# A change to a kernel

A Trainium2 kernel in raw Bass. Each change is traced through the code before it is run; then its result is given, and at the end why.

## The inputs

From the reference program:

~~~python
kernel_name = 'mk_seq_preln_d1_jaxref_r8_d2fe36'
~~~

The reference program's inputs, by name, type and shape:

~~~text
L0_attn_x: float32 [32, 256, 128]
L0_attn_norm_weight: float32 [128]
L0_attn_w_qkv: float32 [3072, 128]
L0_attn_w_out: float32 [128, 1024]
L0_attn_persist_mem: float32 [16, 4, 64]
L0_ffn_wf: float32 [128, 128]
L0_ffn_uf: float32 [128, 128]
L0_ffn_bf: float32 [128]
L0_ffn_wi: float32 [128, 128]
L0_ffn_ui: float32 [128, 128]
L0_ffn_bi: float32 [128]
L0_ffn_wc: float32 [128, 128]
L0_ffn_uc: float32 [128, 128]
L0_ffn_bc: float32 [128]
L0_ffn_wo: float32 [128, 128]
L0_ffn_uo: float32 [128, 128]
L0_ffn_bo: float32 [128]
L0_ffn_in_c: float32 [128]
~~~

## The kernel

This version passes the check below. Parts that the changes do not touch are left out, as marked.

~~~python
import concourse.bass as bass
from concourse import mybir
from contextlib import ExitStack
NB, NT, D = 32, 256, 128
NH, DH, NPM = 16, 64, 4
DI = NH * DH
P = 128
NPAIR = NH // 2
QT = NT // P
NKEY = NT + NPM
NEND = NKEY - 2 * P
Q1 = P - NPM
QE = NT - NEND
SCOL = NT + (NT - Q1)
CHUNKS = [(0, 0, 0), (1, Q1, NT)]
SW0 = P + NPM
WS = 64.0
RS = 256.0
LOWEST = -3e38
EPS_LN = 1e-5
EPS_RMS = 1.1920928955078125e-07
GATES = 3
CONSTS_F32 = [("ident", P), ("cos", 2 * NT), ("sin", 2 * NT), ("ones_sum", 4 * 32), ("ones_end", 2 * P),
              ("sel_shift_end", NH * NEND)]
CONSTS_CAST = [("sel_shift", NH), ("ident", P), ("mask_q", SW0 + NKEY), ("mask_end", NH * NEND),
               ("sel_pair", NPAIR * P)]
def const_slices(consts):
    at, out = 0, {}
    for name, n in consts:
        out[name] = (at, at + n)
        at += n
    return out, at
def wait(eng, sem, count):
    if isinstance(count, int) and count <= 0:
        return
    eng.wait_ge(sem, count)
def build(nc, x, x_last, w_qkv_t, w_out_t, norm_w, pm_k, pm_v, ffn_w, ffn_b, bo_row, consts_f32, consts_cast,
          out):
    f32, f16, bf16 = mybir.dt.float32, mybir.dt.float16, mybir.dt.bfloat16
    ALU = mybir.AluOpType
    ACT = mybir.ActivationFunctionType
    AX = mybir.AxisListType
    C32, _ = const_slices(CONSTS_F32)
    CS, NCONST = const_slices(CONSTS_CAST)
    ctx = ExitStack()
    with ctx:
        def sb(name, shape, dt):
            return ctx.enter_context(nc.sbuf_tensor(name, shape, dt))
        def sem(name):
            return ctx.enter_context(nc.semaphore(name))
# ... lines 51 to 66 left out
        cos = sb("cos", [P, 2 * NT], f32)
        sin = sb("sin", [P, 2 * NT], f32)
        ident_f = sb("ident_f", [P, P], f32)
        ident_b = sb("ident_b", [P, P], bf16)
        mask_q = sb("mask_q", [P, SW0 + NKEY], bf16)
        mask_end = sb("mask_end", [P, NH * NEND], bf16)
        sel_pair = sb("sel_pair", [P, NPAIR, P], f16)
        ones_sum = sb("ones_sum", [P, 4, 32], f32)
        ones_end = sb("ones_end", [P, 2, P], f32)
        bias_raw = sb("bias_raw", [P, 4], f32)
        bias_half = sb("bias_half", [P, 2], f32)
        nw = sb("nw", [P, 1], f32)
        bo_sb = sb("bo_sb", [1, D], f32)
        bo_one = sb("bo_one", [1, P], f32)
        pmk_raw = sb("pmk_raw", [P, NPAIR * NPM], f32)
        sh = sb("sh", [P, QT + 1, 6], f32)
        sh_mv = sb("sh_mv", [P, QT + 1, 2], f32)
        sh_u = sb("sh_u", [P, QT + 1], f32)
        sh_r = sb("sh_r", [P, QT + 1], f32)
        expo = sb("expo", [P, QT + 1], f32)
        gate_col = sb("gate_col", [P, NPAIR], f32)
        eps = sb("eps", [P, QT + 1], f32)
        one_e2 = sb("one_e2", [P, QT + 1], f32)
        e1_e2 = sb("e1_e2", [P, QT + 1], f32)
        carry = sb("carry", [P, NH + 3], f32)
        xn0 = sb("xn0", [P, (QT + 1) * D], f32)
        rope_a = sb("rope_a", [P, 4, 2 * NT], f32)
        rope_b = sb("rope_b", [P, 2, 2 * NT], f32)
        qk = sb("qk", [P, NH, 2 * NKEY], f32)
        k_end = sb("k_end", [P, 2, NPAIR * NEND], f32)
        qk_h = sb("qk_h", [P, NPAIR, 2 * NKEY], f16)
        v_sb = sb("v_sb", [P, 2, DI], f32)
        v_end = sb("v_end", [NPAIR * NEND, DI], f32)
        top = sb("top", [P, 2, QT, 2, 64], f32)
        masked = sb("masked", [P, 2, SW0 + NKEY], bf16)
        prob = sb("prob", [P, 4, 2, SCOL], f32)
        prob_add = sb("prob_add", [P, 4, 2, NT - Q1], f32)
        prob_end = sb("prob_end", [NPAIR * NEND, 2, NPAIR, NEND], f32)
        prob_end_sum = sb("prob_end_sum", [NPAIR * NEND, 2, NEND], f32)
        raw = sb("raw", [P, NPAIR, NT], f32)
        linv = sb("linv", [P, NT], f32)
        linv_hi = sb("linv_hi", [P, NT], f16)
        linv_lo = sb("linv_lo", [P, NT], f16)
        sx = sb("sx", [P, QT, 6], f32)
        sx_mv = sb("sx_mv", [P, QT, 2], f32)
        sx_b = sb("sx_b", [P, QT], f32)
        sx_r = sb("sx_r", [P, QT], f32)
        xn = sb("xn", [P, QT * D], f32)
        xt_hi = sb("xt_hi", [P, NT], f16)
        xt_lo = sb("xt_lo", [P, NT], f16)
        th = sb("th", [P, GATES, NT], f32)
        ga = sb("ga", [P, NT], f32)
        gb = sb("gb", [P, NT], f32)
        c2 = sb("c2", [P, NT], f32)
        c_hi = sb("c_hi", [P, NT], f16)
        c_lo = sb("c_lo", [P, NT], f16)
        cf = sb("cf", [P, QT * D], f32)
        v_end_dram = nc.dram_tensor("v_end_scratch", [P, DI], f32, kind="Internal").ap()
        bank = [ctx.enter_context(nc.psum_tensor(f"bank{i}", [P, 512], f32)) for i in range(8)]
        ps_proj = [bank[0], bank[1]]
        ps_st = [bank[2], bank[3]]
        ps_sm = bank[4]
        ps_pv = bank[5]
        ps_sum = bank[6]
        ps_misc = bank[7]
        S = {n: sem(n) for n in (
            "ld_x0 ld_x1 ld_x2 ld_x3 ld_w ld_wv ld_c ld_ident ld_rope ld_ffn ld_small ld_wo v_pm ld_end "
            "casts_act casts_dve casts_pool end_xn end_tr end_hi end_done ve_ready ve_copied ve_stored "
            "h_stats h_rstd h_xn h_tr h_hi_done h_lo_done "
            "qk_proj qk_read rope_mul rope_sum hi_done qk_done sm_ready max_done top_done top_tr top_copied "
            "st_ready exp_done causal_done prob_added pv_ready raw_done sum_ready linv_done r_ready norm_done y_ready x1_done "
            "v_ready v_done v_end sx_done sx_rstd xn_ready xt_ready xt_hi_done xt_lo_done gate_ready gate_read state_done "
            "end_exp end_summed k_end_done cf_ready cf_done fin_sum fin_sum_pool fin_tanh fin_out fin_out_pool stored "
            "dve_pro dve_s dve_h dve_b dve_c pool_h pool_b").split()}
        DVE_H, DVE_B, DVE_C, POOL_H = 1, 2, 1, 2
        SHUF = [i ^ 1 for i in range(32)]
        FIN, FIN_DVE_ADD, FIN_DVE_RES = 8, 6, 5
        FIN_ORDER = (0, 1, 6, 2, 3, 7, 4, 5)
        XCH = (0, 1, 4, NB // 2, NB)
        ld_x = [S[f"ld_x{i}"] for i in range(4)]
        x_d = x.rearrange("b (q p) d -> p b q d", p=P)
        out_d = out.rearrange("b (q p) d -> p b q d", p=P)
        def at3(t, b):
            return t[:, b, :] if isinstance(b, int) else t[:, bass.ds(b, 1), :].rearrange("p o n -> p (o n)")
        def at3s(t, b, lo, hi):
            return t[:, b, lo:hi] if isinstance(b, int) else t[:, bass.ds(b, 1), lo:hi].rearrange("p o n -> p (o n)")
        def iterations(eng, body):
            for j in (0, 1, 2):
                body(j, True, True, j >= 1, j >= 2)
            with eng.Fori(3, NB - 1) as j:
                body(j, True, True, True, True)
            body(NB - 1, False, True, True, True)
            body(NB, False, False, True, True)
            body(NB + 1, False, False, False, True)
        OWN = (slice(0, 64), slice(64, 128))
        def fin_add(eng, g):
            v = pre[:, 4 * g:4 * g + 4, :]
            return eng.tensor_tensor(v, v, cf[:, :].unsqueeze(1).to_broadcast([P, 4, QT * D]), ALU.add)
        def fin_res(eng, g):
            o = x_sb[:, 4 * g:4 * g + 4, :]
            return eng.tensor_tensor(o, o, pre[:, 4 * g:4 * g + 4, :], ALU.add)
        def top_bank(j, h):
            return ps_st[1] if h % 2 and (h > 12 or isinstance(j, int) and j == 0) else ps_sm
        block = ctx.enter_context(nc.Block())
        @block.sync
        def _(sp):
            def const_f32(t, name):
                return sp.dma_start(t, consts_f32[:, C32[name][0]:C32[name][1]])
            def load_x(i):
                lo, hi = XCH[i], XCH[i + 1]
                sp.dma_start(x_sb[:, lo:hi, :].rearrange("p b (q d) -> p b q d", q=QT),
                             x_d[:, lo:hi, :, :]).then_inc(ld_x[i], 16)
            sp.dma_start(x_end[:, :], x_last).then_inc(S["ld_end"], 16)
            load_x(0)
            const_f32(ident_f[:, :], "ident").then_inc(S["ld_ident"], 16)
            sp.dma_start(nw[:, :], norm_w).then_inc(S["ld_ident"], 16)
            sp.dma_start(bias_raw[:, :], ffn_b).then_inc(S["ld_ident"], 16)
            const_f32(cos[:, :], "cos").then_inc(S["ld_rope"], 16)
            const_f32(sin[:, :], "sin").then_inc(S["ld_rope"], 16)
            sp.dma_start(c_raw, consts_cast).then_inc(S["ld_c"], 16)
            sp.dma_start(pmk_raw[:, :], pm_k).then_inc(S["ld_small"], 16)
            sp.dma_start(bo_sb[:, :], bo_row).then_inc(S["ld_small"], 16)
            const_f32(ones_sum[:, :, :].rearrange("p c n -> p (c n)"), "ones_sum").then_inc(S["ld_small"], 16)
            const_f32(ones_end[:, :, :].rearrange("p e n -> p (e n)"), "ones_end").then_inc(S["ld_small"], 16)
            const_f32(k_end[:, :, :].rearrange("p e n -> p (e n)"), "sel_shift_end").then_inc(S["ld_small"], 16)
            load_x(1)
            sp.dma_start(f_raw, ffn_w).then_inc(S["ld_ffn"], 16)
            sp.dma_start(wo_sb[:, :, :], w_out_t.rearrange("(c p) d -> p c d", p=P)).then_inc(S["ld_wo"], 16)
            load_x(2)
            load_x(3)
            sp.wait_ge(S["ve_copied"], 2)
            sp.dma_start(v_end_dram, raw[:, 0:4, :].rearrange("p c n -> p (c n)")).then_inc(S["ve_stored"], 16)
            sp.wait_ge(S["ve_stored"], 16)
            def body(j, h, a, b, c):
                if not a:
                    return
                wait(sp, S["pv_ready"], NPAIR * j)
                src = v_end_dram[NEND * j:NEND * j + NEND, :] if isinstance(j, int) else v_end_dram[bass.ds(j * NEND, NEND), :]
                for s in range(NPAIR):
                    sp.dma_start(v_end[s * NEND:(s + 1) * NEND, :], src).then_inc(S["v_end"], 16)
                sp.wait_ge(S["v_done"], 4 * j + 2)
                sp.dma_start(v_sb[0:NPM, 0, :], pm_v).then_inc(S["v_pm"], 16)
            iterations(nc.sync, body)
            for g in (0, 1, 2, 6, 3, 7, 4, 5):
                if g < FIN_DVE_RES:
                    sp.wait_ge(S["fin_out"], g + 1)
                else:
                    sp.wait_ge(S["fin_out_pool"], (6, 7, 5).index(g) + 1)
                sp.dma_start(out_d[:, 4 * g:4 * g + 4, :, :],
                             x_sb[:, 4 * g:4 * g + 4, :].rearrange("p b (q d) -> p b q d", q=QT)).then_inc(S["stored"], 16)
            sp.wait_ge(S["stored"], 16 * FIN)
        @block.gpsimd
        def _(pool):
            G = nc.gpsimd
            G.memset(expo[:, :], -0.5).then_inc(S["casts_pool"], 1)
            G.memset(top[:, :, :, :, :], 0.0).then_inc(S["casts_pool"], 1)
            G.memset(h_hi[:, 0:NPM], 0.0).then_inc(S["casts_pool"], 1)
            G.memset(h_lo[:, 0:NPM], 0.0).then_inc(S["casts_pool"], 1)
            G.memset(bo_one[:, :], WS).then_inc(S["casts_pool"], 1)
            G.memset(eps[:, :], EPS_LN).then_inc(S["casts_pool"], 1)
            G.memset(one_e2[:, :], 1.0 + EPS_RMS).then_inc(S["casts_pool"], 1)
            G.memset(e1_e2[:, :], EPS_LN * EPS_RMS).then_inc(S["casts_pool"], 1)
            def factors(n, count, base):
                v, u = sh_mv[:, 0:n, 1], sh_u[:, 0:n]
                pool.wait_ge(S["h_stats"], count)
                G.tensor_tensor(u, v, one_e2[:, 0:n], ALU.mult).then_inc(S["pool_h"], 1)
                pool.wait_ge(S["pool_h"], base + 1)
                G.tensor_tensor(u, u, e1_e2[:, 0:n], ALU.add).then_inc(S["pool_h"], 1)
                pool.wait_ge(S["pool_h"], base + 2)
                G.tensor_tensor(sh_r[:, 0:n], u, expo[:, 0:n], ALU.pow).then_inc(S["h_rstd"], 1)
            pool.wait_ge(S["casts_pool"], 8)
            factors(QT + 1, 1, 0)
            pool.wait_ge(S["ld_rope"], 32)
            def causal(bj, s):
                pool.wait_ge(S["exp_done"], NH * bj + 2 * s + 2)
                G.tensor_tensor(gate_col[:, s:s + 1], expo[:, 0:1], expo[:, 0:1], ALU.mult)
                c0 = prob[:, s % 4, :, 0:P]
                c1 = prob[:, s % 4, :, NT:NT + P]
                G.affine_select(out=c0, in_=c0, compare_op=ALU.is_ge, fill=0.0, base=NPM,
                                pattern=[[0, 2], [1, P]], channel_multiplier=-1)
                G.affine_select(out=c1, in_=c1, compare_op=ALU.is_ge, fill=0.0, base=0,
                                pattern=[[0, 2], [1, P]], channel_multiplier=-1).then_inc(S["causal_done"], 1)
            def body(j, h, a, b, c):
                bj, cj = j - 1, j - 2
                for s in range(NPAIR):
                    if a:
                        pool.wait_ge(S["qk_read"], NPAIR * j + s + 1)
                        G.tensor_tensor(rope_b[:, s % 2, :], rope_b[:, s % 2, :], sin[:, :], ALU.mult).then_inc(S["rope_mul"], 1)
                    if b:
                        causal(bj, s)
                    if a:
                        pool.wait_ge(S["rope_mul"], NPAIR * j + s + 1)
                        G.tensor_tensor(rope_a[:, s % 4, :], rope_a[:, s % 4, :], rope_b[:, s % 2, :],
                                        ALU.add).then_inc(S["rope_sum"], 1)
                    if h and s == 3:
                        factors(QT, j + 2, POOL_H * (j + 1))
                    if c and s == 2:
                        pool.wait_ge(S["sx_done"], cj + 1)
                        G.tensor_tensor(sx_b[:, :], sx_mv[:, :, 1], eps[:, 0:QT], ALU.add).then_inc(S["pool_b"], 1)
                        pool.wait_ge(S["pool_b"], cj + 1)
                        G.tensor_tensor(sx_r[:, :], sx_b[:, :], expo[:, 0:QT], ALU.pow).then_inc(S["sx_rstd"], 1)
            iterations(nc.gpsimd, body)
            pool.wait_ge(S["cf_done"], 1)
            for g in range(FIN_DVE_ADD, FIN):
                fin_add(G, g).then_inc(S["fin_sum_pool"], 1)
            pool.wait_ge(S["x1_done"], NB)
            for g in (6, 7, 5):
                pool.wait_ge(S["fin_tanh"], FIN_ORDER.index(g) + 1)
                fin_res(G, g).then_inc(S["fin_out_pool"], 1)
        @block.scalar
        def _(act):
            A = nc.scalar
            act.dma_start(w_raw[:, 0:2 * DI], w_qkv_t[:, 0:2 * DI]).then_inc(S["ld_w"], 16)
            act.dma_start(w_raw[:, 2 * DI:3 * DI], w_qkv_t[:, 2 * DI:3 * DI]).then_inc(S["ld_wv"], 16)
            def cast(ins):
                ins.then_inc(S["casts_act"], 1)
            act.wait_ge(S["ld_ident"], 48)
            cast(A.activation(bias_half[:, :], bias_raw[:, 0:2], ACT.Copy, scale=0.5))
            act.wait_ge(S["ld_w"], 16)
            cast(A.activation(w_hi[:, 0:2 * DI], w_raw[:, 0:2 * DI], ACT.Copy, scale=WS))
            def h_high(count, read=0):
                act.wait_ge(S["h_tr"], count)
                wait(act, S["v_ready"], read)
                A.activation(h_hi[:, NPM:NKEY], ps_st[0][:, 0:NT], ACT.Copy, scale=nw[:, :]).then_inc(S["h_hi_done"], 1)
            h_high(1)
            act.wait_ge(S["end_tr"], 1)
            A.activation(h_end[:, 0, :], ps_sum[:, 0:P], ACT.Copy, scale=nw[:, :]).then_inc(S["end_hi"], 1)
            act.wait_ge(S["ld_wv"], 16)
            cast(A.activation(w_hi[:, 2 * DI:3 * DI], w_raw[:, 2 * DI:3 * DI], ACT.Copy, scale=WS))
            act.wait_ge(S["ld_c"], 16)
            def const(name):
                return c_raw[:, CS[name][0]:CS[name][1]]
            cast(A.copy(qk[:, :, NT:NT + NKEY], const("sel_shift").unsqueeze(2).to_broadcast([P, NH, NKEY])))
            cast(A.copy(ident_b[:, :], const("ident")))
            cast(A.copy(mask_q[:, :], const("mask_q")))
            act.wait_ge(S["ld_small"], 80)
            act.wait_ge(S["casts_act"], 4)
            pk = pmk_raw[:, :].rearrange("p (c n) -> p c n", c=NPAIR)
# ... lines 305 to 307 left out
            def late_casts():
                cast(A.copy(mask_end[:, :], const("mask_end")))
                cast(A.copy(sel_pair[:, :, :].rearrange("p c n -> p (c n)"), const("sel_pair")))
                act.wait_ge(S["ld_ffn"], 16)
                fr = f_raw.rearrange("p (g n) -> p g n", g=8)
                cast(A.activation(f_hi[:, 0:4, :], fr[:, 0:4, :], ACT.Copy, scale=WS))
                cast(A.activation(f_hi[:, 4:8, :], fr[:, 4:8, :], ACT.Copy, scale=WS / 2))
            def end_values():
                for u in range(2):
                    act.wait_ge(S["ve_ready"], u + 1)
                    A.activation(raw[:, 2 * u:2 * u + 2, :].rearrange("p c n -> p (c n)"), bank[6 + u][:, :], ACT.Copy,
                                 scale=1.0 / WS).then_inc(S["ve_copied"], 1)
            def hi(j, s):
                act.wait_ge(S["rope_sum"], NPAIR * j + s + 1)
                wait(act, S["sm_ready"], NH * (j - 1) + 2 * s + 2)
                A.activation(qk_h[:, s, :].rearrange("p (u n) -> p u n", u=2)[:, :, 0:NT],
                             rope_a[:, s % 4, :].rearrange("p (u n) -> p u n", u=2), ACT.Copy).then_inc(S["hi_done"], 1)
            def full(j, s):
                wait(act, S["st_ready"], NH * (j - 1) + 2 * s + 2)
                if isinstance(j, int) and j == 0 and s == 0:
                    act.wait_ge(S["casts_act"], 9)
                for e in range(2):
                    h, own = 2 * s + e, OWN[e]
                    ins = A.activation(qk[own, h, 0:2 * (NT + NPM)].rearrange("p (u n) -> p u n", u=2)[:, :, 0:NT],
                                       rope_a[own, s % 4, :].rearrange("p (u n) -> p u n", u=2), ACT.Copy)
                ins.then_inc(S["qk_done"], 1)
            def exp(bj, h):
                s = h // 2
                act.wait_ge(S["st_ready"], NH * bj + h + 1)
                if h % 2 == 0:
                    wait(act, S["sum_ready"], 4 * bj + (s - 4) // 2 + 1)
                if h == 2:
                    wait(act, S["pv_ready"], NPAIR * bj)
                    wait(act, S["end_summed"], bj)
                    A.activation(prob_end[:, :, :, :].rearrange("p e s q -> p (e s q)"),
                                 ps_st[0][0:NPAIR * NEND, SCOL:SCOL + NH * NEND], ACT.Exp).then_inc(S["end_exp"], 1)
                A.activation(prob[:, s % 4, h % 2, :], ps_st[h % 2][:, 0:SCOL], ACT.Exp).then_inc(S["exp_done"], 1)
            def spread_top(j, half, parities):
                act.wait_ge(S["top_tr"], 2 * j + half + 1)
                wait(act, S["st_ready"], NH * (j - 1) + NH // 2 * (half + 1))
                o = (ps_misc, ps_sm)[half]
                for e in parities:
                    h0, h1 = NH // 2 * half + e, NH // 2 * (half + 1)
                    ins = A.activation(qk[OWN[1 - e], h0:h1:2, 0:NT],
                                       o[OWN[1 - e], 0:NT].unsqueeze(1).to_broadcast([64, NPAIR // 2, NT]), ACT.Copy)
                if parities[-1] == 1:
                    ins.then_inc(S["top_copied"], 1)
            def raw_copy(bj, s):
                act.wait_ge(S["pv_ready"], NPAIR * bj + s + 1)
                if s == 0:
                    wait(act, S["y_ready"], bj)
                if isinstance(bj, int) and bj == 0 and s == 0:
                    act.wait_ge(S["ve_stored"], 16)
                A.activation(raw[:, s, :], ps_pv[:, 0:NT], ACT.Copy, scale=1.0 / RS).then_inc(S["raw_done"], 1)
            def body(j, h, a, b, c):
                bj, cj = j - 1, j - 2
                for s in range(NPAIR):
                    if a and s == 7:
                        hi(j, s - 1)
                    if b:
                        exp(bj, 2 * s)
                        exp(bj, 2 * s + 1)
                    if c and s == 4:
                        act.wait_ge(S["xt_ready"], cj + 1)
                        wait(act, S["gate_ready"], 2 * cj)
                        A.activation(xt_hi[:, :], ps_misc[:, 0:NT], ACT.Copy).then_inc(S["xt_hi_done"], 1)
                    if a and 1 <= s < 7:
                        hi(j, s - 1)
                    if a and s >= 1:
                        full(j, s - 1)
                    if isinstance(j, int) and j == 0 and s == 4:
                        end_values()
                        late_casts()
                    if c and s == 5:
                        act.wait_ge(S["gate_ready"], 2 * cj + 1)
                        wait(act, S["state_done"], cj)
                        A.activation(th[:, 0, :], ps_misc[:, 0:NT], ACT.Tanh, bias=bias_half[:, 0:1],
                                     scale=0.5 / WS)
                        A.activation(th[:, 1, :], ps_misc[:, NT:2 * NT], ACT.Tanh, bias=bias_half[:, 1:2],
                                     scale=0.5 / WS).then_inc(S["gate_read"], 1)
                        act.wait_ge(S["gate_ready"], 2 * cj + 2)
                        A.activation(th[:, 2, :], ps_proj[0][:, 0:NT], ACT.Tanh, bias=bias_raw[:, 2:3],
                                     scale=1.0 / WS)
                        A.activation(at3(pre, cj), ps_proj[0][:, NT:2 * NT], ACT.Copy).then_inc(S["gate_read"], 1)
                    if b and s >= 1:
                        raw_copy(bj, s - 1)
                    if a and s >= 6:
                        spread_top(j, 0, (s - 6,))
                if a:
                    def value_copy(n):
                        act.wait_ge(S["v_ready"], 4 * j + n + 1)
                        if n == 0:
                            wait(act, S["pv_ready"], NPAIR * j)
                        A.activation(v_sb[:, n // 2, (n % 2) * 512:(n % 2) * 512 + 512], ps_proj[n % 2][:, :], ACT.Copy,
                                     scale=1.0 / WS).then_inc(S["v_done"], 1)
                    hi(j, NPAIR - 1)
                    value_copy(0)
                if b:
                    raw_copy(bj, NPAIR - 1)
                if a:
                    for n in range(1, 4):
                        value_copy(n)
                if h:
                    h_high(j + 2, 4 * j + 4)
                if a:
                    full(j, NPAIR - 1)
                    act.wait_ge(S["qk_done"], NPAIR * j + NPAIR)
                    wait(act, S["st_ready"], NH * (j - 1) + 3)
                    for e in range(2):
                        ins = A.activation(k_end[OWN[e], e, :].rearrange("p (s n) -> p s n", s=NPAIR),
                                           qk[OWN[e], e::2, NKEY + QE:NKEY + NT], ACT.Copy)
                    ins.then_inc(S["k_end_done"], 1)
                    spread_top(j, 1, (0, 1))
# ... lines 421 to 434 left out
        def _(dve):
            V = nc.vector
            chain = [0]
            def link(ins):
                chain[0] += 1
                ins.then_inc(S["dve_pro"], 1)
                dve.wait_ge(S["dve_pro"], chain[0])
            def moments(src, mv, n):
                for q in range(n):
                    last = V.bn_aggr(mv[:, q, :], src[:, q, :])
                return last
            def normalise(q, src):
                return V.tensor_scalar(xn0[:, q * D:(q + 1) * D], src, sh_mv[:, q, 0:1], sh_r[:, q:q + 1],
                                       ALU.subtract, ALU.mult)
            def h_low(count):
                dve.wait_ge(S["h_hi_done"], count)
                V.scalar_tensor_tensor(h_lo[:, NPM:NKEY], ps_st[0][:, 0:NT], nw[:, :], h_hi[:, NPM:NKEY],
                                       ALU.mult, ALU.subtract).then_inc(S["h_lo_done"], 1)
            dve.wait_ge(S["ld_end"], 16)
            V.bn_stats(sh[:, QT, :], x_end[:, :])
            dve.wait_ge(ld_x[0], 16)
# ... lines 456 to 465 left out
            V.scalar_tensor_tensor(w_lo[:, 0:2 * DI], w_raw[:, 0:2 * DI], WS, w_hi[:, 0:2 * DI], ALU.mult,
                                   ALU.subtract).then_inc(S["casts_dve"], 1)
            dve.wait_ge(S["ld_rope"], 32)
            def end_low():
                dve.wait_ge(S["end_hi"], 1)
                V.scalar_tensor_tensor(h_end[:, 1, :], ps_sum[:, 0:P], nw[:, :], h_end[:, 0, :],
                                       ALU.mult, ALU.subtract).then_inc(S["end_done"], 1)
                dve.wait_ge(S["casts_act"], 3)
                V.scalar_tensor_tensor(w_lo[:, 2 * DI:3 * DI], w_raw[:, 2 * DI:3 * DI], WS, w_hi[:, 2 * DI:3 * DI],
                                       ALU.mult, ALU.subtract).then_inc(S["casts_dve"], 1)
            def scan_starts():
                dve.wait_ge(S["casts_act"], 13)
                fr = f_raw.rearrange("p (g n) -> p g n", g=8)
                for u, scale in ((0, WS), (4, WS / 2)):
                    V.scalar_tensor_tensor(f_lo[:, u:u + 4, :], fr[:, u:u + 4, :], scale, f_hi[:, u:u + 4, :], ALU.mult,
                                           ALU.subtract).then_inc(S["casts_dve"], 1)
                link(V.memset(c2[:, :], 2.0))
                link(V.tensor_scalar(c2[:, :], c2[:, :], bias_raw[:, 3:4], None, ALU.mult))
                link(V.tensor_copy(c_hi[:, :], c2[:, :]))
                link(V.tensor_tensor(c_lo[:, :], c2[:, :], c_hi[:, :], ALU.subtract))
            def body(j, h, a, b, c):
                bj, cj = j - 1, j - 2
                kh, kb, kc = [0], [0], [0]
                def carry_wait(column):
                    V.tensor_tensor(carry[:, column:column + 1], expo[:, 0:1], expo[:, 0:1], ALU.mult)
                def link_h(ins):
                    kh[0] += 1
                    ins.then_inc(S["dve_h"], 1)
                    dve.wait_ge(S["dve_h"], DVE_H * j + kh[0])
                def link_b(ins):
                    kb[0] += 1
                    ins.then_inc(S["dve_b"], 1)
                    dve.wait_ge(S["dve_b"], DVE_B * bj + kb[0])
                def link_c(ins):
                    kc[0] += 1
                    ins.then_inc(S["dve_c"], 1)
                    dve.wait_ge(S["dve_c"], DVE_C * cj + kc[0])
                def maxima(h):
                    dve.wait_ge(S["sm_ready"], NH * j + h + 1)
                    if h in (0, NH // 2):
                        wait(dve, S["top_tr"], 2 * (j - 1) + 1 + h // (NH // 2))
                        if isinstance(j, int) and j == 0:
                            dve.wait_ge(S["casts_pool"], 2)
                    carry_wait(h)
                    for q, c0, n in ((0, 0, SW0), (1, SW0, NKEY)):
                        ins = V.tensor_tensor_reduce(masked[:, h % 2, c0:c0 + n], top_bank(j, h)[:, c0:c0 + n], mask_q[:, c0:c0 + n], 1.0,
                                                     LOWEST, ALU.add, ALU.max, top[:, h // 8, q, 0, h:h + 1])
                    ins.then_inc(S["max_done"], 1)
                def copy_top(half):
                    n = NH // 2
                    dve.wait_ge(S["max_done"], NH * j + n * (half + 1))
                    V.tensor_copy(top[:, half, :, 1, n * half:n * half + n],
                                  top[:, half, :, 0, n * half:n * half + n]).then_inc(S["top_done"], 1)
                def add_chunks(s):
                    dve.wait_ge(S["causal_done"], NPAIR * bj + s + 1)
                    wait(dve, S["sum_ready"], 4 * bj + (s - 4) // 2 + 1)
                    V.tensor_tensor(prob_add[:, s % 4, :, :], prob[:, s % 4, :, Q1:NT], prob[:, s % 4, :, NT:SCOL],
                                    ALU.add).then_inc(S["prob_added"], 1)
                def divide(n):
                    dve.wait_ge(S["r_ready"], 4 * cj + n + 1)
                    if n == 0:
                        dve.wait_ge(S["raw_done"], NPAIR * cj + NPAIR)
                    r = (ps_pv, ps_sum)[n % 2]
                    o = raw[:, 2 * n:2 * n + 2, :].rearrange("p c n -> p (c n)")
                    V.tensor_tensor(o, r[:, :], o, ALU.mult).then_inc(S["norm_done"], 1)
                for s in range(NPAIR):
                    if isinstance(j, int) and j == 0:
                        if s == 1:
                            end_low()
                        if s == 6:
                            scan_starts()
                    if a:
                        if s >= 2 and b:
                            maxima(2 * s - 4)
                        dve.wait_ge(S["qk_proj"], NPAIR * j + s + 1)
                        wait(dve, S["qk_done"], NPAIR * j + s - 3)
                        wait(dve, S["rope_sum"], NPAIR * j + s - 1)
                        V.tensor_tensor(rope_a[:, s % 4, :], ps_proj[s % 2][:, :], cos[:, :], ALU.mult)
                        V.stream_shuffle(rope_b[:, s % 2, :], ps_proj[s % 2][:, :], SHUF).then_inc(S["qk_read"], 1)
                        if s >= 2 and not b:
                            maxima(2 * s - 4)
                    if b and s == 2:
                        dve.wait_ge(S["end_exp"], bj + 1)
                        wait(dve, S["sum_ready"], 4 * bj)
                        V.tensor_reduce(prob_end_sum[:, :, :], prob_end[:, :, :, :].rearrange("p e s q -> p e q s"), AX.X,
                                        ALU.add).then_inc(S["end_summed"], 1)
                    if c and s <= 1:
                        divide(2 * s)
                        divide(2 * s + 1)
                    if a and s >= 2:
                        maxima(2 * s - 3)
                    if c and s == 3:
                        dve.wait_ge(S["sx_rstd"], cj + 1)
                        wait(dve, S["xt_ready"], cj)
                        for q in range(QT):
                            last = V.tensor_scalar(xn[:, q * D:(q + 1) * D], at3s(x_sb, cj, q * D, (q + 1) * D),
                                                   sx_mv[:, q, 0:1], sx_r[:, q:q + 1], ALU.subtract, ALU.mult)
                        last.then_inc(S["xn_ready"], 1)
                    if a and s == 5:
                        copy_top(0)
                    if h and s == 0:
                        if isinstance(j, int):
                            for i in range(1, 4):
                                if j == (0 if i == 1 else 2):
# ... lines 570 to 595 left out
                    if c and s == 6:
                        dve.wait_ge(S["gate_read"], 2 * cj + 2)
                        V.scalar_tensor_tensor(ga[:, :], th[:, 0, :], 1.0, c2[:, :], ALU.add, ALU.mult).then_inc(S["dve_s"], 1)
                        V.scalar_tensor_tensor(gb[:, :], th[:, 1, :], 1.0, th[:, 2, :], ALU.add, ALU.mult).then_inc(S["dve_s"], 1)
                    if c and s == 7:
                        dve.wait_ge(S["dve_s"], 4 * cj + 2)
                        V.scalar_tensor_tensor(c2[:, :], ga[:, :], 0.5, gb[:, :], ALU.mult, ALU.add).then_inc(S["dve_s"], 1)
                if a:
                    maxima(12)
# ... lines 605 to 639 left out
        def _(pe):
            T = nc.tensor
            pe.wait_ge(S["ld_ident"], 48)
            def transpose_x(j):
                pe.wait_ge(S["h_xn"], j + 1)
                for q in range(QT):
                    last = T.transpose(ps_st[0][:, q * P:(q + 1) * P], xn0[:, q * D:(q + 1) * D], ident_f[:, :])
                last.then_inc(S["h_tr"], 1)
# ... lines 648 to 650 left out
            SPLIT = [(0, 0), (0, 1), (1, 0)]
            H, W, FW = (h_hi, h_lo), (w_hi, w_lo), (f_hi, f_lo)
            pe.wait_ge(S["casts_dve"], 1)
            def end_values():
                pe.wait_ge(S["end_done"], 1)
                pe.wait_ge(S["casts_dve"], 2)
                for u in range(2):
                    for i, (p, q) in enumerate(SPLIT):
                        last = T.matmul(bank[6 + u][:, :], h_end[:, p, :], W[q][:, 2 * DI + u * 512:2 * DI + u * 512 + 512],
                                        start=(i == 0), stop=(i == 2))
                    last.then_inc(S["ve_ready"], 1)
            def project(j, s):
                if s == 0:
                    pe.wait_ge(S["h_lo_done"], j + 1)
                if s >= 2:
                    pe.wait_ge(S["qk_read"], NPAIR * j + s - 1)
                else:
                    wait(pe, S["v_done"], 4 * j - 1 + s)
                for u in range(2):
                    col = u * DI + s * P
                    for i, (p, q) in enumerate(SPLIT):
                        last = T.matmul(ps_proj[s % 2][:, u * NT:(u + 1) * NT], W[q][:, col:col + P],
                                        H[p][:, NPM:NKEY], start=(i == 0), stop=(i == 2))
                last.then_inc(S["qk_proj"], 1)
            def values(j, n):
                if n < 2:
                    pe.wait_ge(S["qk_read"], NPAIR * j + 7 + n)
                else:
                    pe.wait_ge(S["v_done"], 4 * j + n - 1)
                kc, col = n // 2, 2 * DI + (n % 2) * 512
                for i, (p, q) in enumerate(SPLIT):
                    last = T.matmul(ps_proj[n % 2][:, :], H[p][:, kc * P:kc * P + P], W[q][:, col:col + 512],
                                    start=(i == 0), stop=(i == 2))
                last.then_inc(S["v_ready"], 1)
            def scores_for_max(j, h):
                s, e = h // 2, h % 2
                if e == 0:
                    pe.wait_ge(S["hi_done"], NPAIR * j + s + 1)
                ps = top_bank(j, h)
                two_banks = h > 12 or isinstance(j, int) and j == 0
                wait(pe, S["max_done"], NH * j + h - (1 if two_banks else 0))
                if h == 13:
                    wait(pe, S["exp_done"], NH * (j - 1) + NH)
                if h == 0:
                    wait(pe, S["top_copied"], 2 * j)
                for q, c0, n in ((0, 0, SW0), (1, SW0, NKEY)):
                    last = T.matmul(ps[:, c0:c0 + n], qk_h[OWN[e], s, q * P:(q + 1) * P], qk_h[OWN[e], s, NT:NT + n],
                                    start=True, stop=True)
                last.then_inc(S["sm_ready"], 1)
            def transpose_top(j, half):
                pe.wait_ge(S["top_done"], 2 * j + half + 1)
                if half == 0:
                    wait(pe, S["gate_read"], 2 * (j - 2) + 1)
                o = (ps_misc, ps_sm)[half]
                for q in range(QT):
                    last = T.transpose(o[:, q * P:(q + 1) * P], top[:, half, q, :, :].rearrange("p a b -> p (a b)"),
                                       ident_f[:, :])
                last.then_inc(S["top_tr"], 1)
            def scores_t(bj, h):
                s, e = h // 2, h % 2
                if isinstance(bj, int) and bj == 0 and h == 0:
                    pe.wait_ge(S["ld_small"], 80)
                    pe.wait_ge(S["ld_wo"], 16)
                if h == 0:
                    pe.wait_ge(S["top_copied"], 2 * bj + 1)
                if h == 2:
                    pe.wait_ge(S["top_copied"], 2 * bj + 2)
                if e == 0:
                    pe.wait_ge(S["qk_done"], NPAIR * bj + s + 1)
                wait(pe, S["exp_done"], NH * bj + h - 1)
                ps = ps_st[e]
                for kc, q0, c0 in CHUNKS:
# ... lines 723 to 732 left out
            def attend(bj, s):
                pe.wait_ge(S["causal_done"], NPAIR * bj + s + 1)
                wait(pe, S["raw_done"], NPAIR * bj + s)
                if s == 0:
                    pe.wait_ge(S["v_done"], 4 * bj + 4)
                    pe.wait_ge(S["v_end"], 16 * NPAIR * (bj + 1))
                    pe.wait_ge(S["v_pm"], 16 * (bj + 1))
                    pe.wait_ge(S["end_exp"], bj + 1)
                    wait(pe, S["norm_done"], 4 * bj)
                for kc, q0, c0 in CHUNKS:
                    for e in range(2):
# ... lines 744 to 765 left out
            def spread(bj, n):
                if n == 0:
                    pe.wait_ge(S["linv_done"], bj + 1)
                    pe.wait_ge(S["raw_done"], NPAIR * bj + NPAIR)
                if n >= 2:
                    pe.wait_ge(S["norm_done"], 4 * bj + n - 1)
                r = (ps_pv, ps_sum)[n % 2]
                for u in range(2):
                    T.matmul(r[:, u * NT:(u + 1) * NT], sel_pair[:, 2 * n + u, :], linv_hi[:, :], start=True, stop=False)
                    last = T.matmul(r[:, u * NT:(u + 1) * NT], sel_pair[:, 2 * n + u, :], linv_lo[:, :],
                                    start=False, stop=True)
                last.then_inc(S["r_ready"], 1)
            def project_out(bj, n, b):
                pe.wait_ge(S["norm_done"], 4 * bj + n + 1)
                if n == 0 and b:
                    pe.wait_ge(S["top_copied"], 2 * (bj + 1) + 1)
                for s in (2 * n, 2 * n + 1):
                    for q in range(QT):
                        last = T.matmul(ps_misc[:, q * D:(q + 1) * D], raw[:, s, q * P:(q + 1) * P], wo_sb[:, s, :],
                                        start=(s == 0 and q == 0), stop=(s == NPAIR - 1 and q == QT - 1),
                                        skip_group_check=True)
                if n == 3:
                    last.then_inc(S["y_ready"], 1)
            def transpose_xn(cj):
                pe.wait_ge(S["xn_ready"], cj + 1)
                for q in range(QT):
                    last = T.transpose(ps_misc[:, q * P:(q + 1) * P], xn[:, q * D:(q + 1) * D], ident_f[:, :])
                last.then_inc(S["xt_ready"], 1)
            def gates(j, cj, a):
                pe.wait_ge(S["xt_lo_done"], cj + 1)
                wait(pe, S["state_done"], cj)
                X, C = (xt_hi, xt_lo), (c_hi, c_lo)
                if a:
                    pe.wait_ge(S["qk_read"], NPAIR * j + 5)
                for g in range(GATES):
                    o = (ps_misc, ps_proj[0])[g // 2][:, (g % 2) * NT:(g % 2) * NT + NT]
# ... lines 802 to 812 left out
            def body(j, h, a, b, c):
                bj, cj = j - 1, j - 2
                for s in range(NPAIR):
                    if a and s >= 2 and b:
                        scores_for_max(j, 2 * s - 4)
                    if a:
                        if c and s == 6:
                            pe.wait_ge(S["gate_read"], 2 * cj + 2)
                        project(j, s)
                    if c and s == 4:
                        transpose_xn(cj)
                    if isinstance(j, int) and j == 0 and s == 3:
                        end_values()
                    if a and s >= 2 and not b:
                        scores_for_max(j, 2 * s - 4)
                    if c and s == 1:
                        spread(cj, 0)
                        spread(cj, 1)
                    if b:
                        scores_t(bj, 2 * s)
                    if c and s == 1:
                        project_out(cj, 0, b)
                        spread(cj, 2)
                    if a and s >= 2:
                        scores_for_max(j, 2 * s - 3)
                    if b:
                        scores_t(bj, 2 * s + 1)
                    if a and s == 6:
                        transpose_top(j, 0)
                    if c and s == 1:
                        project_out(cj, 1, b)
                        spread(cj, 3)
                        project_out(cj, 2, b)
                        project_out(cj, 3, b)
                    if c and s == 5:
                        gates(j, cj, a)
                    if b and s >= 1:
                        attend(bj, s - 1)
                        if s in (3, 5, 7):
                            sums(bj, (s - 3) // 2)
                if isinstance(j, int) and j == 0:
                    pe.wait_ge(S["casts_pool"], 8)
                    pe.wait_ge(S["casts_act"], 13)
                    pe.wait_ge(S["ve_copied"], 2)
                if isinstance(j, int) and j == 1:
                    pe.wait_ge(S["casts_dve"], 4)
                for n in range(4):
                    if a:
                        scores_for_max(j, 12 + n)
                        values(j, n)
                    if b and n == 0:
                        attend(bj, NPAIR - 1)
                if h:
                    wait(pe, S["exp_done"], NH * bj + NH - 1)
                    transpose_x(j + 1)
                if b:
                    sums(bj, 3)
                if a:
                    transpose_top(j, 1)
            iterations(nc.tensor, body)
            pe.wait_ge(S["state_done"], NB)
            C = (c_hi, c_lo)
            for t in range(QT):
                o = ps_misc[:, t * D:(t + 1) * D]
                for i, (p, q) in enumerate(SPLIT):
                    T.matmul(o, C[p][:, t * P:(t + 1) * P], FW[q][:, 7, :], start=(i == 0), stop=False)
                last = T.matmul(o, bo_one[:, :], bo_sb[:, :], start=False, stop=True)
            last.then_inc(S["cf_ready"], 1)
def constants():
    import numpy as np
    packed = []
    for consts in (CONSTS_F32, CONSTS_CAST):
        cols, n = const_slices(consts)
        packed.append((cols, np.zeros((P, n), np.float32)))
    def put(name, a):
        for cols, c in packed:
            if name in cols:
                c[:a.shape[0], cols[name][0]:cols[name][1]] = a
    f = np.arange(0, DH, 2, dtype=np.float32) / np.float32(DH)
    inv = (np.float32(1.0) / np.power(np.float32(10000.0), f)).astype(np.float32)
    ang = np.arange(NT, dtype=np.float32)[:, None] * inv[None, :]
    ang = np.repeat(ang, 2, axis=1).T
    sign = np.where(np.arange(DH) % 2 == 0, -1.0, 1.0).astype(np.float32)[:, None]
    both = np.array([DH ** -0.5, 1.0], np.float32) / np.float32(WS)
    put("cos", np.concatenate([np.tile(np.cos(ang), (2, 1)) * f for f in both], axis=1))
    put("sin", np.concatenate([np.tile(np.sin(ang) * sign, (2, 1)) * f for f in both], axis=1))
    put("ident", np.eye(P, dtype=np.float32))
    p = np.arange(P)[:, None]
    mask = np.zeros((P, SW0 + NKEY))
    mask[:, 0:SW0] = np.where(np.arange(SW0)[None, :] > p + NPM, -1e30, 0.0)
    mask[:, SW0 + P:] = mask[:, 0:SW0]
    put("mask_q", mask)
    n = NPAIR * NEND
    row, col = np.arange(n)[:, None], np.arange(n)[None, :]
    own = (row // NEND == col // NEND) & (row % NEND <= col % NEND)
    put("mask_end", np.tile(np.where(own, 0.0, -1e30), (1, 2)))
    sel = np.zeros((P, NPAIR, P))
    shift, shift_end, ones_end = np.zeros((P, NH)), np.zeros((P, 2, n)), np.zeros((P, 2, P))
    for h in range(NH):
        sel[32 * (h % 4) + h // 4, h // 2, 64 * (h % 2):64 * (h % 2) + 64] = 1.0
        s, e = h // 2, h % 2
        shift[64 * (1 - e) + h, h] = -1.0
        shift_end[64 * (1 - e) + h, e, s * NEND:(s + 1) * NEND] = -1.0
        ones_end[s * NEND:(s + 1) * NEND, e, 32 * (h % 4) + h // 4:32 * (h % 4) + 32:4] = 1.0 / RS
    put("sel_pair", sel.reshape(P, -1))
    put("sel_shift", shift)
    put("sel_shift_end", shift_end.reshape(P, -1))
    put("ones_end", ones_end.reshape(P, -1))
    ones = np.zeros((P, 4, 32))
    for g in range(4):
        ones[:, g, g::4] = 1.0 / RS
    put("ones_sum", ones.reshape(P, -1))
    return [c for _, c in packed]
def kernel(**inputs):
    import numpy as np
    import concourse.bacc as bacc
    from concourse import mybir as mb
    from concourse.bass_utils import run_bass_kernel_spmd
    a = {k[3:]: np.asarray(v) for k, v in inputs.items()}
    pm = a["attn_persist_mem"]
    c_f32, c_cast = constants()
# ... lines 934 to 950 left out
    args = [nc.dram_tensor(k, v.shape, mb.dt.from_np(v.dtype), kind="ExternalInput").ap() for k, v in arrays.items()]
    args.append(nc.dram_tensor("out", (NB, NT, D), mb.dt.float32, kind="ExternalOutput").ap())
# ... lines 953 to 956 left out
~~~

## The check

Each version is built for the chip and then run in the instruction-level simulator with its race detector on. The run must end, and the outputs must be finite and agree with the reference within bounds. A version can fail by a data race, a semaphore race, a deadlock, NaN or inf, wrong values, a read of memory that it has not written, or a refusal by the build. The simulator fills memory that was never written with NaN and refuses most reads of bytes that still belong to an earlier tile. The race detector takes semaphore waits and drains, with what follows from them, as order. Queue order serves between TensorE's matmuls and transposes, except in the row-tile case below; on another engine it does not order a compute instruction's write after an earlier compute instruction's read, whatever the distance. It also counts as data races, when nothing orders them, two engines on one PSUM bank and 32-partition quadrant, reads included; two matmuls from different row tiles of one tiling mode into one bank and quadrant; and two Pool instructions in which different Q7 cores both read or both write the same 16 partitions, the cores being counted from each operand's start partition. A wait on an engine's compute instruction covers its earlier compute instructions. Most reads of SBUF or PSUM bytes last written under another tensor's name are refused, padding included.

## Change 1, to the kernel above

~~~diff
--- before.py
+++ after.py
@@ -92,6 +92,7 @@
         xn0 = sb("xn0", [P, (QT + 1) * D], f32)
         rope_a = sb("rope_a", [P, 4, 2 * NT], f32)
         rope_b = sb("rope_b", [P, 2, 2 * NT], f32)
+        rope_c = sb("rope_c", [P, 2, 2 * NT], f32)
         qk = sb("qk", [P, NH, 2 * NKEY], f32)
         k_end = sb("k_end", [P, 2, NPAIR * NEND], f32)
         qk_h = sb("qk_h", [P, NPAIR, 2 * NKEY], f16)
@@ -130,16 +131,15 @@
         ps_sum = bank[6]
         ps_misc = bank[7]
         S = {n: sem(n) for n in (
-            "ld_x0 ld_x1 ld_x2 ld_x3 ld_w ld_wv ld_c ld_ident ld_rope ld_ffn ld_small ld_wo v_pm ld_end "
+            "sp_tick ld_x0 ld_x1 ld_x2 ld_x3 ld_w ld_wv ld_c ld_ident ld_rope ld_ffn ld_small ld_wo v_pm ld_end "
             "casts_act casts_dve casts_pool end_xn end_tr end_hi end_done ve_ready ve_copied ve_stored "
             "h_stats h_rstd h_xn h_tr h_hi_done h_lo_done "
-            "qk_proj qk_read rope_mul rope_sum hi_done qk_done sm_ready max_done top_done top_tr top_copied "
+            "qk_proj qk_read swapped rope_sum hi_done qk_done sm_ready max_done top_done top_tr top_copied "
             "st_ready exp_done causal_done prob_added pv_ready raw_done sum_ready linv_done r_ready norm_done y_ready x1_done "
             "v_ready v_done v_end sx_done sx_rstd xn_ready xt_ready xt_hi_done xt_lo_done gate_ready gate_read state_done "
             "end_exp end_summed k_end_done cf_ready cf_done fin_sum fin_sum_pool fin_tanh fin_out fin_out_pool stored "
             "dve_pro dve_s dve_h dve_b dve_c pool_h pool_b").split()}
         DVE_H, DVE_B, DVE_C, POOL_H = 1, 2, 1, 2
-        SHUF = [i ^ 1 for i in range(32)]
         FIN, FIN_DVE_ADD, FIN_DVE_RES = 8, 6, 5
         FIN_ORDER = (0, 1, 6, 2, 3, 7, 4, 5)
         XCH = (0, 1, 4, NB // 2, NB)
@@ -197,14 +197,25 @@
             sp.wait_ge(S["ve_copied"], 2)
             sp.dma_start(v_end_dram, raw[:, 0:4, :].rearrange("p c n -> p (c n)")).then_inc(S["ve_stored"], 16)
             sp.wait_ge(S["ve_stored"], 16)
+            def swap(j, s):
+                sp.wait_ge(S["qk_read"], NPAIR * j + s + 1)
+                sp.sem_inc(S["sp_tick"], 1)
+                wait(sp, S["rope_sum"], NPAIR * j + s - 1)
+                sp.sem_inc(S["sp_tick"], 1)
+                for i in range(2):
+                    sp.dma_start(rope_c[i::2, s % 2, :], rope_b[1 - i::2, s % 2, :]).then_inc(S["swapped"], 16)
             def body(j, h, a, b, c):
                 if not a:
                     return
+                for s in range(NPAIR):
+                    swap(j, s)
                 wait(sp, S["pv_ready"], NPAIR * j)
+                sp.sem_inc(S["sp_tick"], 1)
                 src = v_end_dram[NEND * j:NEND * j + NEND, :] if isinstance(j, int) else v_end_dram[bass.ds(j * NEND, NEND), :]
                 for s in range(NPAIR):
                     sp.dma_start(v_end[s * NEND:(s + 1) * NEND, :], src).then_inc(S["v_end"], 16)
                 sp.wait_ge(S["v_done"], 4 * j + 2)
+                sp.sem_inc(S["sp_tick"], 1)
                 sp.dma_start(v_sb[0:NPM, 0, :], pm_v).then_inc(S["v_pm"], 16)
             iterations(nc.sync, body)
             for g in (0, 1, 2, 6, 3, 7, 4, 5):
@@ -236,7 +247,6 @@
                 G.tensor_tensor(sh_r[:, 0:n], u, expo[:, 0:n], ALU.pow).then_inc(S["h_rstd"], 1)
             pool.wait_ge(S["casts_pool"], 8)
             factors(QT + 1, 1, 0)
-            pool.wait_ge(S["ld_rope"], 32)
             def causal(bj, s):
                 pool.wait_ge(S["exp_done"], NH * bj + 2 * s + 2)
                 G.tensor_tensor(gate_col[:, s:s + 1], expo[:, 0:1], expo[:, 0:1], ALU.mult)
@@ -249,14 +259,11 @@
             def body(j, h, a, b, c):
                 bj, cj = j - 1, j - 2
                 for s in range(NPAIR):
-                    if a:
-                        pool.wait_ge(S["qk_read"], NPAIR * j + s + 1)
-                        G.tensor_tensor(rope_b[:, s % 2, :], rope_b[:, s % 2, :], sin[:, :], ALU.mult).then_inc(S["rope_mul"], 1)
                     if b:
                         causal(bj, s)
                     if a:
-                        pool.wait_ge(S["rope_mul"], NPAIR * j + s + 1)
-                        G.tensor_tensor(rope_a[:, s % 4, :], rope_a[:, s % 4, :], rope_b[:, s % 2, :],
+                        pool.wait_ge(S["swapped"], 32 * (NPAIR * j + s + 1))
+                        G.tensor_tensor(rope_a[:, s % 4, :], rope_a[:, s % 4, :], rope_c[:, s % 2, :],
                                         ALU.add).then_inc(S["rope_sum"], 1)
                     if h and s == 3:
                         factors(QT, j + 2, POOL_H * (j + 1))
@@ -539,9 +546,9 @@
                             maxima(2 * s - 4)
                         dve.wait_ge(S["qk_proj"], NPAIR * j + s + 1)
                         wait(dve, S["qk_done"], NPAIR * j + s - 3)
-                        wait(dve, S["rope_sum"], NPAIR * j + s - 1)
+                        wait(dve, S["swapped"], 32 * (NPAIR * j + s - 1))
                         V.tensor_tensor(rope_a[:, s % 4, :], ps_proj[s % 2][:, :], cos[:, :], ALU.mult)
-                        V.stream_shuffle(rope_b[:, s % 2, :], ps_proj[s % 2][:, :], SHUF).then_inc(S["qk_read"], 1)
+                        V.tensor_tensor(rope_b[:, s % 2, :], ps_proj[s % 2][:, :], sin[:, :], ALU.mult).then_inc(S["qk_read"], 1)
                         if s >= 2 and not b:
                             maxima(2 * s - 4)
                     if b and s == 2:
@@ -892,7 +899,7 @@
     inv = (np.float32(1.0) / np.power(np.float32(10000.0), f)).astype(np.float32)
     ang = np.arange(NT, dtype=np.float32)[:, None] * inv[None, :]
     ang = np.repeat(ang, 2, axis=1).T
-    sign = np.where(np.arange(DH) % 2 == 0, -1.0, 1.0).astype(np.float32)[:, None]
+    sign = np.where(np.arange(DH) % 2 == 0, 1.0, -1.0).astype(np.float32)[:, None]
     both = np.array([DH ** -0.5, 1.0], np.float32) / np.float32(WS)
     put("cos", np.concatenate([np.tile(np.cos(ang), (2, 1)) * f for f in both], axis=1))
     put("sin", np.concatenate([np.tile(np.sin(ang) * sign, (2, 1)) * f for f in both], axis=1))
~~~

### Trace

1. The diff, hunk by hunk.
 - `rope_c`, `[P, 2, 2 * NT]` f32, is added to SBUF: 4096 bytes per partition.
 - Semaphore `sp_tick` is added, `rope_mul` becomes `swapped`, and `SHUF` goes.
 - SP gains `swap(j, s)`: waits on `qk_read` and `rope_sum`, then two DMAs from `rope_b` to `rope_c` on alternating partitions, each adding 16 to `swapped`. `body` calls it eight times before the `v_end` work. `sp_tick` increments are put between waits.
 - Pool loses its `ld_rope` wait, its `sin` multiply and the waits on `qk_read` and `rope_mul`. Its add now waits on `swapped` and reads `rope_c`.
 - DVE replaces the shuffle by a multiply with `sin`, and its slot wait moves from `rope_sum` to `swapped`.
 - `sign` in `constants()` is flipped.

2. Arithmetic of the rotation. Before, partition p held proj[p^1] * sin[p], where sin carried -1 on even p. Now `rope_b[p]` is proj[p] * sin'[p], and `rope_c[i::2]` takes `rope_b[1-i::2]`, so rope_c[p] = proj[p^1] * sin'[p^1]. The angle is repeated over each pair, so only the sign matters: an even p receives the sign of an odd row, now -1; an odd p receives +1. The value is the same as before.

3. Operands and removed waits. The DVE multiply has one PSUM input, `ps_proj[s % 2]`, and one SBUF input, `sin`, both at partition 0 and f32. The Trainium skill's page on PSUM permits one PSUM tensor input to a VectorE instruction. DVE has its own `dve.wait_ge(S["ld_rope"], 32)` before the loop, covering `cos` and `sin`. Pool no longer reads `sin`, so its lost wait takes nothing away. The Pool add is ordered behind the DVE write of `rope_a` through `qk_read`, the SP wait and `swapped`.

4. Slots. Swap (j, s) overwrites `rope_c[s % 2]`, last read by the add of s-2. That add makes `rope_sum` 8j + s - 1, which is exactly what SP waits for. DVE overwrites `rope_b[s % 2]`, last read by swap s-2, whose end brings `swapped` to 32 * (8j + s - 1). That is DVE's wait. `rope_a[s % 4]` still has its `qk_done` wait of 8j + s - 3. The counts themselves agree.

5. Can increments of two swaps mix on `swapped`? Take j=0, s=0 and s=1. Swap 1 waits for `qk_read` 2 and for `rope_sum` 0, which is skipped. DVE's step s=1 waits for `swapped` 0, also skipped. So swap 1 may be issued while swap 0 is in flight. Pool's wait for `swapped` 32 could then be filled partly by swap 1's engines. The Trainium skill's page on DMA states this hazard: when two DMAs in flight share one semaphore, a wait for the earlier one can pass before its data has landed. In general swap s+1 needs only `rope_sum` 8j + s, which says nothing of swap s. This is a real fault, provided that the run reaches it.

6. Does the SP queue reach the first swap? Before its loop SP executes, unchanged:
 `sp.wait_ge(S["ve_copied"], 2)`, then the store of `raw`, then `sp.wait_ge(S["ve_stored"], 16)`. Only afterwards does `iterations(nc.sync, body)` run `body(0, ...)`, which begins with `swap(0, 0)`. Previously SP did nothing in this place that the rotation needed. The question is therefore who supplies `ve_copied`, and whether that needs a swap.

7. `ve_copied` is incremented in ACT's `end_values()`, twice, after `ve_ready` 1 and 2. The printed call to it is in ACT's body: `if isinstance(j, int) and j == 0 and s == 4:`. ACT at j=0, with a true and b and c false, goes:
 - s=0: no `hi` and no `full`.
 - s=1: `if a and 1 <= s < 7: hi(j, s - 1)`, so `hi(0, 0)` runs. Its first line is `act.wait_ge(S["rope_sum"], NPAIR * j + s + 1)`, that is, `rope_sum` 1.
 - s=2, 3, 4: `hi(0, 1)`, `hi(0, 2)`, `hi(0, 3)` wait for `rope_sum` 2, 3, 4, with `full` after each.
 - s=4, afterwards: `end_values()`.
 So ACT needs `rope_sum` 4 before it can raise `ve_copied` at all.

8. Who raises `rope_sum`? The printed writer is the Pool add, now behind `pool.wait_ge(S["swapped"], 32 * (NPAIR * j + s + 1))`. For j=0, s=0 that is `swapped` 32. `swapped` is incremented by the two DMAs in SP's `swap`, nowhere else in the printed lines. The circle at the first trip:
 - SP waits for `ve_copied` 2, before `swap(0, 0)`.
 - ACT waits for `rope_sum` 1 in `hi(0, 0)`, before `end_values()`.
 - Pool waits for `swapped` 32, before its first add.

9. Is there any way round it? SP's wait stands on its queue ahead of the loop, and the instruction that would satisfy Pool lies behind it on the same queue. ACT's wait stands likewise on one queue; the Trainium skill describes ScalarE as strict FIFO. The PE's own `end_values` gives `ve_ready`, not `ve_copied`. PE could raise `ve_ready`, but ACT is not there to use it. ACT's omitted lines 305 to 307 stand before `late_casts` and the definition of `end_values`, and lines 421 to 434 follow the body; the printed call remains the one at s=4. Before the change the Pool add needed only `qk_read` and Pool's own multiply, so ACT could reach s=4 with SP still parked. The change puts SP into that chain without moving its initial wait.

10. Other engines at the stop. DVE at j=0 does s=0 and s=1 without `swapped`, then at s=2 waits for 32 * 1 = 32 and stops, unless it stops earlier at the maxima behind `sm_ready`. PE waits for `hi_done` at s=2. Neither can release the circle.

11. Remaining places. `sp_tick` is incremented only by SP and has no printed waiter. The later `v_end` and `v_pm` DMAs now follow the eight swaps; body j needs `pv_ready` 8j, which attention of iteration j supplies from values loaded in body j-1, so no second circle appears there. `rope_c` takes only 4 KiB, and the whole space total cannot be formed from the printed lines. The omitted parts of `attend`, `body`, `gates`, `kernel`, `scores_t` and `sums` are not needed for the circle.

12. Weighing. Two faults are found: the shared `swapped` count between adjacent swaps, and the circle SP, ACT, Pool at j=0. The first needs swaps to be issued; the second prevents even `swap(0, 0)` on every schedule. The forecast is that the run stops in the first iteration with these engines waiting on each other.

Verdict before the run: it deadlocks (chance of passing: 2 in 100).

### Result

The version deadlocked.

~~~text
DeadlockException: Deadlock detected!
simulate(): machine quiescent with 51 timeline(s) still parked — deadlock:
  core 0 I-1707: parked on SemWait { wait: SyncWait { sync_type: semaphore, id: 133, ant_name: Some("swapped"), wait_mode: sem_ge_imm, wait_value: Some(32), wait_reg: None }, receive_overhead_ns: 7 }
  core 0 I-2842: parked on SemWait { wait: SyncWait { sync_type: semaphore, id: 135, ant_name: Some("hi_done"), wait_mode: sem_ge_imm, wait_value: Some(1), wait_reg: None }, receive_overhead_ns: 29 }
  core 0 I-445: parked on SemWait { wait: SyncWait { sync_type: semaphore, id: 133, ant_name: Some("swapped"), wait_mode: sem_ge_imm, wait_value: Some(32), wait_reg: None }, receive_overhead_ns: 35 }
[cut]
~~~

## Trying a fix

Steps 6 to 9 found this circle: the message parks two timelines on `swapped` 32 and one on `hi_done` 1, and is then cut. The repair is to issue iteration 0's swaps before SP waits for `ve_copied` 2, and to separate step 5's mixed counts.

~~~diff
--- before.py
+++ after.py
@@ -135,5 +135,5 @@
             "casts_act casts_dve casts_pool end_xn end_tr end_hi end_done ve_ready ve_copied ve_stored "
             "h_stats h_rstd h_xn h_tr h_hi_done h_lo_done "
-            "qk_proj qk_read swapped rope_sum hi_done qk_done sm_ready max_done top_done top_tr top_copied "
+            "qk_proj qk_read swapped0 swapped1 rope_sum hi_done qk_done sm_ready max_done top_done top_tr top_copied "
             "st_ready exp_done causal_done prob_added pv_ready raw_done sum_ready linv_done r_ready norm_done y_ready x1_done "
             "v_ready v_done v_end sx_done sx_rstd xn_ready xt_ready xt_hi_done xt_lo_done gate_ready gate_read state_done "
@@ -195,7 +195,4 @@
             load_x(2)
             load_x(3)
-            sp.wait_ge(S["ve_copied"], 2)
-            sp.dma_start(v_end_dram, raw[:, 0:4, :].rearrange("p c n -> p (c n)")).then_inc(S["ve_stored"], 16)
-            sp.wait_ge(S["ve_stored"], 16)
             def swap(j, s):
                 sp.wait_ge(S["qk_read"], NPAIR * j + s + 1)
@@ -204,5 +201,5 @@
                 sp.sem_inc(S["sp_tick"], 1)
                 for i in range(2):
-                    sp.dma_start(rope_c[i::2, s % 2, :], rope_b[1 - i::2, s % 2, :]).then_inc(S["swapped"], 16)
+                    sp.dma_start(rope_c[i::2, s % 2, :], rope_b[1 - i::2, s % 2, :]).then_inc(S[f"swapped{s % 2}"], 16)
             def body(j, h, a, b, c):
                 if not a:
@@ -210,4 +207,8 @@
                 for s in range(NPAIR):
                     swap(j, s)
+                if isinstance(j, int) and j == 0:
+                    sp.wait_ge(S["ve_copied"], 2)
+                    sp.dma_start(v_end_dram, raw[:, 0:4, :].rearrange("p c n -> p (c n)")).then_inc(S["ve_stored"], 16)
+                    sp.wait_ge(S["ve_stored"], 16)
                 wait(sp, S["pv_ready"], NPAIR * j)
                 sp.sem_inc(S["sp_tick"], 1)
@@ -263,5 +264,5 @@
                         causal(bj, s)
                     if a:
-                        pool.wait_ge(S["swapped"], 32 * (NPAIR * j + s + 1))
+                        pool.wait_ge(S[f"swapped{s % 2}"], 32 * (NPAIR // 2 * j + s // 2 + 1))
                         G.tensor_tensor(rope_a[:, s % 4, :], rope_a[:, s % 4, :], rope_c[:, s % 2, :],
                                         ALU.add).then_inc(S["rope_sum"], 1)
@@ -547,5 +548,5 @@
                         dve.wait_ge(S["qk_proj"], NPAIR * j + s + 1)
                         wait(dve, S["qk_done"], NPAIR * j + s - 3)
-                        wait(dve, S["swapped"], 32 * (NPAIR * j + s - 1))
+                        wait(dve, S[f"swapped{s % 2}"], 32 * (NPAIR // 2 * j + s // 2))
                         V.tensor_tensor(rope_a[:, s % 4, :], ps_proj[s % 2][:, :], cos[:, :], ALU.mult)
                         V.tensor_tensor(rope_b[:, s % 2, :], ps_proj[s % 2][:, :], sin[:, :], ALU.mult).then_inc(S["qk_read"], 1)
~~~

The eight swaps of j=0 need only `qk_read` and `rope_sum`, so ACT reaches `end_values()`; the store still precedes every `v_end` load. Per parity, swap s+2 waits for the add of s, so no foreign increment fills a count: Pool awaits 32 * (4j + s//2 + 1), DVE 32 * (4j + s//2). Risks are the extra semaphore, orderings that the removed Pool waits lent to omitted lines, and the alternating-partition DMAs, never yet run. A pass is likelier than not. Chance of passing: 77 in 100.

The patched version passed the check.

The run confirms that the circle is gone and the check passes; nothing was run on a chip. The patch cures the fault. It gives up an early store: `v_end_dram` is filled only after all eight swaps of j=0 are issued, although `ve_copied` 2 needs only the first four. The split into `swapped0` and `swapped1` was not tested alone, so its need is not proven by a run.

## Why change 1 failed

The deciding rule comes from the code: a wait ahead on a queue must not need what lies behind it. In the passing kernel the same SP wait was harmless, because Pool's add needed only `qk_read` and its own multiply. A chip would hang too (not run): the Trainium skill on debugging hangs lists unsatisfiable semaphore waits as a cause.

The trace in hindsight. The forecast of the trace was right. Steps 6 to 8 decided it. Step 9 is false in "PE could raise `ve_ready`": PE calls `end_values()` at s == 3, but `scores_for_max(0, 0)` at s=2 first waits for `hi_done` 1; step 10 itself places PE there. Step 10's "unless it stops earlier at the maxima" is also false: at j=0, `maxima(0)` follows the `swapped` 32 wait. Neither touches the circle.

The second fault, step 5's shared `swapped` count, was real by the Trainium skill on DMA, but the failing run never reached it. The patched version lacks it: neighbouring swaps count on different semaphores, and swap s+2 waits for `rope_sum` 8j + s + 1, which covers the add that waited for swap s. No verdict rested on left-out lines.

To carry over. When a change places new work on a queue behind existing one-time waits, follow each such wait back through its producers and check that none of them now needs the new work.
